# A change to a kernel

A Trainium2 kernel in raw Bass. Each change is traced through the code before it is run; then its result is given, and at the end why.

## The inputs

From the reference program:

~~~python
kernel_name = 'mk_xattn_ffn_d4_seqx_r8_d59ff1'
~~~

The reference program's inputs, by name, type and shape:

~~~text
x: float32 [4, 256, 128]
ctx_1024: float32 [4, 64, 128]
fside_SxS2_0: float32 [256, 64]
mask_BxS_bf1: bool [4, 256]
L0_xattn_Wq: float32 [128, 128]
L0_xattn_Wk: float32 [128, 128]
L0_xattn_Wv: float32 [128, 128]
L0_xattn_Wo: float32 [128, 128]
L0_ffn_Wr: float32 [128, 8]
L0_ffn_W1: float32 [8, 128, 512]
L0_ffn_W2: float32 [8, 512, 128]
L1_xattn_fm_w: float32 [8, 8]
L1_xattn_fm_b: float32 [8]
L1_xattn_fc_w: float32 [128, 256]
L1_xattn_fc_b: float32 [128]
L1_ffn_gate_w: float32 [16, 128]
L1_ffn_Wg: float32 [16, 512, 128]
L1_ffn_Wu: float32 [16, 512, 128]
L1_ffn_Wd: float32 [16, 128, 512]
L1_ffn_Sg: float32 [256, 128]
L1_ffn_Su: float32 [256, 128]
L1_ffn_Sd: float32 [128, 256]
L2_xattn_W_q: float32 [128, 128]
L2_xattn_W_k: float32 [128, 128]
L2_xattn_W_v: float32 [128, 128]
L2_xattn_W_o: float32 [128, 128]
L2_ffn_Wr: float32 [128, 16]
L2_ffn_Wg: float32 [16, 128, 64]
L2_ffn_Wu: float32 [16, 128, 64]
L2_ffn_Wd: float32 [16, 64, 128]
L2_ffn_Sg: float32 [128, 128]
L2_ffn_Su: float32 [128, 128]
L2_ffn_Sd: float32 [128, 128]
L3_xattn_Wq: float32 [16, 128, 64]
L3_xattn_Wk: float32 [16, 128, 64]
L3_xattn_Wv: float32 [16, 128, 64]
L3_xattn_Wo: float32 [1024, 128]
L3_ffn_router_w: float32 [8, 128]
L3_ffn_gate_w: float32 [8, 352, 128]
L3_ffn_up_w: float32 [8, 352, 128]
L3_ffn_down_w: float32 [8, 128, 352]
~~~

## The kernel

This version passes the check below. Parts that the changes do not touch are left out, as marked.

~~~python
import math
from contextlib import ExitStack
import concourse.bass as bass
from concourse import mybir
ALU = mybir.AluOpType
ACT = mybir.ActivationFunctionType
AX = mybir.AxisListType
F32 = mybir.dt.float32
BF16 = mybir.dt.bfloat16
I32 = mybir.dt.int32
U8 = mybir.dt.uint8
P = 128
D = 128
TOK = 1024
T = TOK // P
B = 4
KEYS = 64
BK = B * KEYS
H = 16
PAIRS = H // 2
HALF = TOK // 2
EPS = 1e-5
ND = [8, 16, 8, 64]
SCALE = [8 ** -0.5, 128 ** -0.5, 8 ** -0.5, 64 ** -0.5]
CLIP = 50.0
E = [8, 16, 16, 8]
CAP = [320, 128]
CREDIT = 2
N_SUB = 8
DIGITS = 10
W_COLS = [512 + 512, 3 * 512, 3 * 128]
# ... lines 32 to 37 stand in the diff
    with ExitStack() as ctx:
        def sb(name, shape, dt=F32):
            return ctx.enter_context(nc.sbuf_tensor(name, shape, dt))
        sems = {}
        def S(name):
            if name not in sems:
                sems[name] = ctx.enter_context(nc.semaphore(name.replace(" ", "_")))
            return sems[name]
        bank = [ctx.enter_context(nc.psum_tensor(f"bank{i}", [P, 512], F32)) for i in range(8)]
        x = sb("x", [P, T, D])
        xn = sb("xn", [P, T, D])
        xnT = sb("xnT", [P, TOK])
        st6 = sb("st6", [P, T, 6])
        mv = sb("mv", [P, T, 2])
        ve = sb("ve", [P, T])
        rstd = sb("rstd", [P, T])
        neghalf = sb("neghalf", [P, T])
        ident = sb("ident", [P, P])
        hm8 = sb("hm8", [P, 16])
        hm16 = sb("hm16", [P, 8])
        hm64 = sb("hm64", [P, 2])
        iota_row = sb("iota_row", [P, P])
        iota_col = sb("iota_col", [P, 1])
        chan_i = sb("chan_i", [P, 1], I32)
        sgn_i = sb("sgn_i", [P, 1], I32)
        sgn = sb("sgn", [P, 1])
        mod16 = sb("mod16", [P, 1])
        mod8_i = sb("mod8_i", [P, 1], I32)
        rev = sb("rev", [P, 16])
        zero_bf = sb("zero_bf", [P, 512], BF16)
        ones_row = sb("ones_row", [1, P])
        ctx_sb = sb("ctx_sb", [P, BK])
        ctx_dup = sb("ctx_dup", [P, B, 2, KEYS])
        fside_sb = sb("fside_sb", [P, 2, KEYS])
        qm8 = sb("qm8", [P, T], U8)
        qm = sb("qm", [P, T])
        aw0_sb = sb("aw0_sb", [P, 4, D])
        aw1_sb = sb("aw1_sb", [P, 2, D])
        aw2_sb = sb("aw2_sb", [P, 4, D])
        wbig = sb("wbig", [P, 4 * WMAX + 4 * 8 * D])
        wring = wbig[:, 0:4 * WMAX].rearrange("p (u n) -> p u n", u=4)
        aw3_sb = wbig[:, 4 * WMAX:4 * WMAX + 4 * 8 * D].rearrange("p (a c d) -> p a c d", a=4, c=8)
        w3 = wbig[:, 0:8 * F3_UNIT]
        fmrep = sb("fmrep", [P, 9])
        fm2 = sb("fm2", [P, 2, 8, 2, 8])
        fmb_all = sb("fmb_all", [P, 8])
        bias_col = sb("bias_col", [P, 1])
        fcb_row = sb("fcb_row", [1, D])
        A = sb("A", [P, B, H, KEYS])
        Vb = sb("Vb", [P, B * PAIRS * 128])
        projT = sb("projT", [P, 2, BK])
        kblk = sb("kblk", [P, 2, TOK])
        xa = sb("xa", [P, 2, D])
        xaT = sb("xaT", [P, 2, P])
        lg = sb("lg", [P, 2, H, KEYS])
        pr = sb("pr", [P, 2, H, KEYS])
        mx = sb("mx", [P, 2, H])
        rden = sb("rden", [P, 2, H])
        rden2 = sb("rden2", [P, 2, H])
        PT = sb("PT", [P, 2, 2, 512])
        on = sb("on", [P, 2, 256])
        onT = sb("onT", [P, 2, 256])
        hm4 = sb("hm4", [P, 4])
        wqT = sb("wqT", [P, D])
        ones2 = sb("ones2", [P, 2, 32])
        table_try = sb("table_try", [P, 1])
        kb0 = kblk[:, 1, :].rearrange("p (b j k) -> p b j k", b=B, j=4)
        A_flat = A[:, :, :, :].rearrange("p b h k -> p (b h k)")
        kb2 = wring[:, 3, 0:1024].rearrange("p (b r s k) -> p b r s k", b=B, r=2, s=2)
        xb2 = wring[:, 2, 1024:1536].rearrange("p (j k d) -> p j k d", j=2, k=2)
        xbT2 = wring[:, 3, 1024:1536].rearrange("p (j q) -> p j q", j=2)
        qT2 = PT[:, 0, 0, :].rearrange("p (j q) -> p j q", j=2)
        rd2 = PT[:, 0, 1, :].rearrange("p (j q) -> p j q", j=2)
        ob2 = PT[:, 1, 0, :].rearrange("p (j q) -> p j q", j=2)
        kb1 = A_flat[:, 2048:4096].rearrange("p (c b j k) -> p c b j k", c=2, b=B, j=4)
        bias4 = sb("bias4", [P, 4])
        kT3 = kblk[:, 1, :].rearrange("p (i n) -> p i n", i=4)
        A3 = A[:, :, :, :].rearrange("p b (q c s) k -> p q s c b k", q=4, c=2)
        qf1 = kblk[:, 0, :].rearrange("p (j c q) -> p j c q", j=2, c=2)
        xbT1 = kblk[:, 1, 0:512].rearrange("p (j q) -> p j q", j=2)
        mxT1 = kblk[:, 1, 512:1024].rearrange("p (j q) -> p j q", j=2)
        rd1 = PT[:, 0, 0, :].rearrange("p (c q) -> p c q", c=2)
        ob1 = PT[:, 0, 1, :].rearrange("p (c q) -> p c q", c=2), PT[:, 1, 0, :].rearrange("p (c q) -> p c q", c=2)
        xb1 = PT[:, 1, 1, :].rearrange("p (j k d) -> p j k d", j=2, k=2)
        sel4 = sb("sel4", [P, 4])
        mx1 = sb("mx1", [P, 2, 4, 32])
        less = sb("less", [P, 2, 2, KEYS])
        ones1 = sb("ones1", [P, 2, 16])
        vb1 = wring[:, 3, 0:1024].rearrange("p (b c s n) -> p b c s n", b=B, c=PAIRS, s=2)
        vb2 = wring[:, 2, 0:1024].rearrange("p (b j r n) -> p b j r n", b=B, j=4, r=2)
        pe2 = [v[:, :, :, :].rearrange("p j h k -> p (j h k)").rearrange("p (i n) -> p i n", i=4) for v in (lg, pr)]
        wr_sb = [sb(f"wr{i}_sb", [P, E[i]]) for i in range(4)]
        rl = sb("rl", [P, T * 16])
        rp = sb("rp", [P, T * 16])
        rq = sb("rq", [P, T * 16])
        rk = sb("rk", [P, T * 16])
        r1 = sb("r1", [P, T * 16])
        r2 = sb("r2", [P, T * 16])
        rm = sb("rm", [P, T])
        rr = sb("rr", [P, T])
        ones_bf = sb("ones_bf", [P, P], BF16)
        tri_bf = sb("tri_bf", [P, P], BF16)
        kstep = sb("kstep", [P, DIGITS, 8], I32)
        best = sb("best", [P, 2, 16, 8])
        cand = sb("cand", [P, 16, 8], I32)
        ind = sb("ind", [P, T, 16 * 7], BF16)
        above = sb("above", [P, P], BF16)
        tied = sb("tied", [P, P], BF16)
        taken = sb("taken", [P, P], BF16)
        room = sb("room", [P, 16])
        fits = sb("fits", [P, P])
        slotc = sb("slotc", [P, P])
        sg = sb("sg", [P, 2, 512])
        hh = PT[:, :, :, :].rearrange("p a b n -> p (a b) n")
        yT = sb("yT", [P, 2, 512])
        sh1_sb = sb("sh1_sb", [P, 6, P])
        sh2_sb = sb("sh2_sb", [P, 3, P])
# ... lines 155 to 161 stand in the diff
        tok8 = sb("tok8", [P, 1])
        tok16 = sb("tok16", [P, 1])
        tile_no = sb("tile_no", [P, T])
        tile_p1 = sb("tile_p1", [P, T])
        row8 = sb("row8", [P, 8])
        lg_bf = lg[:, :, :, :].bitcast(BF16).rearrange("p j h k -> p j (h k)")
        kblk_bf = kblk[:, :, :].bitcast(BF16)
        small = [v.rearrange("p (t e c) -> p t e c", t=T, e=e) for v, e in ((kblk_bf[:, 1, 0:T * 8 * 16], 8), (lg_bf[:, 0, 0:T * P], 16))]
        large = [v.rearrange("p (t e c) -> p t e c", t=T, e=e) for v, e in ((kblk_bf[:, 0, 0:T * 8 * 24], 8), (kblk_bf[:, 0, :], 16))]
        b_num = lg_bf[:, 1, :].rearrange("p (t s k e c) -> p t s k e c", t=T, s=2, k=2, e=4)
        a_num = [v.rearrange("p (t e c) -> p t e c", t=T, e=16) for v in (kblk_bf[:, 1, 0:T * P], lg_bf[:, 1, 0:T * P])]
        own = sb("own", [P, 16, 16])
        tok_ab = sb("tok_ab", [P, 16])
        spread = sb("spread", [P, 8, 16])
        idx = sb("idx", [P, 16], I32)
        second = sb("second", [P, T * 8])
        tile_of = sb("tile_of", [P, T * 8])
        odd64 = sb("odd64", [P, 8])
        of_four = sb("of_four", [96, 4])
        of_block = sb("of_block", [96, 10])
        own0 = sb("own0", [96, 4, 4, 16])
        tok_ab0 = sb("tok_ab0", [96, 2, 16])
        spread0 = sb("spread0", [96, 2, 8, 16])
        empty = sb("empty", [P, 20])
        to_row = sb("to_row", [P, 20], I32)
        from_row = sb("from_row", [P, 20], I32)
        row_lo = sb("row_lo", [P, 20], I32)
        xgr0 = A_flat[:, 0:15 * (D + 8)].rearrange("p (b c) -> p b c", b=15)
        xgr0_last = kblk[:, 1, 0:5 * (D + 8)].rearrange("p (b c) -> p b c", b=5)
        def gathered0(rows, b, cols):
            return xgr0[rows, b, cols] if b < 15 else xgr0_last[rows, b - 15, cols]
        xgT0 = pr[:, :, :, :].rearrange("p j h k -> p (j h k)")[:, 0:10 * P].rearrange("p (j n) -> p j n", j=2)
        yT0 = sb("yT0", [P, 5 * P])
        eo0 = sb("eo0", [P, 10, P])
        ysum = lg[:, :, :, :].rearrange("p j h k -> p (j h k)").rearrange("p (c t d) -> p c t d", c=2, t=T)
        ident_bf = sb("ident_bf", [P, P], BF16)
        pair_of = sb("pair_of", [48, 8, 2, 64], BF16)
        gparts = sb("gparts", [P, T, 48], BF16)
        gT3 = sb("gT3", [48, TOK], BF16)
        pair_id = kblk[0:48, 0, :].rearrange("p (u s m) -> p u s m", u=8, s=2)
        rowd = nc.dram_tensor("rows1", (TOK, D + 16), F32, kind="Internal").ap()
        rowd0 = nc.dram_tensor("rows0", (TOK, D + 8), F32, kind="Internal").ap()
        yd = nc.dram_tensor("choices0", (2 * TOK, D), F32, kind="Internal").ap()
        xd = nc.dram_tensor("residual1", (TOK, D), F32, kind="Internal").ap()
        xd_odd = nc.dram_tensor("residual1_odd", (TOK, D), F32, kind="Internal").ap()
        rowd3 = nc.dram_tensor("rows3", (TOK, 2 * D), F32, kind="Internal").ap()
        slots = Vb[:, 0:BLOCKS * 2 * D].rearrange("p (b c) -> p b c", b=BLOCKS)
        rowpad = sb("rowpad", [P, D])
        yrows = lg[:, :, :, :].rearrange("p j h k -> p (j h k)")[:, 0:BLOCKS * P].rearrange("p (b d) -> p b d", b=BLOCKS)
        h3 = hh[:, 0:2, 0:3 * P]
        hT3 = pr[:, :, :, :].rearrange("p j h k -> p j (h k)")[:, :, 0:3 * P]
        x3T = xaT
        oh_bf = sb("oh_bf", [P, T * 8], BF16)
        k128 = sb("k128", [P, 8])
        blk_row = sb("blk_row", [P, BLOCKS])
        more = sb("more", [P, BLOCKS * 8])
        in_block = kblk_bf[:, 0, 0:T * P].rearrange("p (t r) -> p t r", t=T)
        num3 = kblk_bf[:, 1, 0:T * 2 * BLOCKS].rearrange("p (t k b) -> p t k b", t=T, k=2)
        of_slot = sb("of_slot", [P, T])
        nblk = sb("nblk", [P, 8])
        upto = sb("upto", [P, 8])
        first = sb("first", [P, 8])
        zrow8 = sb("zrow8", [P, 8])
        ebf = sb("ebf", [P, BLOCKS])
        eoff = sb("eoff", [P, BLOCKS], I32)
# ... lines 227 to 252 left out
        def _(sp):
# ... lines 254 to 298 left out
            rowd_t = rowd.rearrange("(p t) c -> p t c", p=P)
# ... lines 300 to 336 left out
        def _(pool):
# ... lines 338 to 343 left out
            chain(pool.memset(ident[:, :], 0.0))
            chain(pool.affine_select(out=ident[:, :], in_=ident[:, :], compare_op=ALU.not_equal, fill=1.0,
# ... lines 346 to 352 left out
            def later_constants():
# ... lines 354 to 370 left out
                chain(pool.memset(mx1[:, :, :, :], 0.0))
                chain(pool.memset(ones1[:, :, :], 0.0))
                for half in range(2):
                    chain(pool.memset(ones1[64 * half:64 * half + 64, half, :], 1.0))
                chain(pool.memset(ones2[:, :, :], 0.0))
                for r in range(2):
                    for half in range(2):
                        c0 = 16 * r + 8 * half
                        chain(pool.memset(ones2[64 * half:64 * half + 64, r, c0:c0 + 8], 1.0))
                for m, nd in ((hm16, 16), (hm64, 64)):
                    nh = P // nd
                    chain(pool.memset(m[:, :], 1.0))
                    chain(pool.affine_select(out=m[:, :], in_=m[:, :], compare_op=ALU.is_ge, fill=0.0,
                                             base=0, pattern=[[-nd, nh]], channel_multiplier=1))
                    chain(pool.affine_select(out=m[:, :], in_=m[:, :], compare_op=ALU.is_ge, fill=0.0,
                                             base=nd - 1, pattern=[[nd, nh]], channel_multiplier=-1))
                chain(pool.iota(iota_row[:, :], pattern=[[1, P]], base=0, channel_multiplier=0,
                          allow_small_or_imprecise_dtypes=True))
                chain(pool.iota(iota_col[:, :], pattern=[[1, 1]], base=0, channel_multiplier=1,
                          allow_small_or_imprecise_dtypes=True))
                chain(pool.iota(rev[:, :], pattern=[[-1, 16]], base=16, channel_multiplier=0,
                          allow_small_or_imprecise_dtypes=True))
                chain(pool.iota(chan_i[:, :], pattern=[[1, 1]], base=0, channel_multiplier=1))
                chain(pool.iota(kstep[:, :, :], pattern=[[0, DIGITS], [1, 8]], base=0, channel_multiplier=0))
                chain(pool.tensor_copy(ident_bf[:, :], ident[:, :]))
                pool.iota(pair_id, pattern=[[2, 8], [1, 2], [0, 64]], base=0, channel_multiplier=0,
                          allow_small_or_imprecise_dtypes=True).then_inc(S("const"), 1)
            def rsqrt(n):
                for h in range(2 if n in BY_HALVES else 1):
                    tiles = slice(4 * h, 4 * h + 4) if n in BY_HALVES else slice(0, T)
                    pool.wait_ge(S("ln_var"), ln_count(n, h))
                    pool.tensor_tensor(out=rstd[:, tiles], in0=ve[:, tiles], in1=neghalf[:, tiles], op=ALU.pow).then_inc(S("ln_rstd"), 1)
                    pool.wait_ge(S("ln_rstd"), ln_count(n, h))
            def clear_values(layer):
                n = ND[layer]
                v = vview(layer)
                if layer:
                    pool.wait_ge(S("x_down"), 32)
                    pool.memset(wring[:, 3, 0:1024], 0.0).then_inc(S("vclear"), 1)
                    pool.wait_ge(S("vclear"), EARLIER["vclear"][layer] + 1)
                    return
                chain(pool.memset(wring[:, 3, 0:B * H * (n + 1)], 0.0))
                chain(pool.memset(v[0:64, :, :, 0, n:n + 1], 1.0))
                pool.memset(v[64:128, :, :, 1, n:n + 1], 1.0).then_inc(S("vclear"), 1)
                pool.wait_ge(S("vclear"), EARLIER["vclear"][layer] + 1)
            def experts0():
                pool.wait_ge(S("rows_in"), 32)
                pool.wait_ge(S("padded"), 32)
                pool.wait_ge(S("idx"), 1)
                def gather(p, k):
                    pool.indirect_dma_start(gathered0(slice(0, P), 5 * p + k, slice(0, D + 8)), None, rowd0,
                                            bass.IndirectOffsetOnAxis(from_row[:, 5 * p + k:5 * p + k + 1], 0)
                                            ).then_inc(S(f"gathered{2 * p + k // 3}"), 16)
                def scatter(p, k):
                    pool.wait_ge(S("eo"), 5 * p + k + 1)
                    pool.indirect_dma_start(yd, bass.IndirectOffsetOnAxis(to_row[:, 5 * p + k:5 * p + k + 1], 0),
                                            eo0[:, 5 * (p % 2) + k, :], None, bounds_check=2 * TOK - 1, oob_is_err=False
                                            ).then_inc(S(f"sent{p % 2}"), 16)
                for p in range(4):
                    for k in range(5):
                        gather(p, k)
                for p in range(4):
                    for k in range(5):
                        scatter(p, k)
            def experts1():
# ... lines 436 to 442 stand in the diff
                    if e >= 2:
                        pool.wait_ge(S(f"sent{e % 2}"), 160 + 16 * (e // 2))
                    pool.indirect_dma_start(xd_odd if e % 2 else xd, bass.IndirectOffsetOnAxis(idx[:, e:e + 1], 0), eo[:, e % 3, :], None,
                                            compute_op=ALU.add).then_inc(S(f"sent{e % 2}"), 16)
                for e in range(4):
# ... lines 448 to 456 stand in the diff
                    pool.memset(wring[:, 2, 0:1024], 0.0).then_inc(S("vclear"), 1)
                    rsqrt(4)
                elif layer == 0:
                    clear_values(0)
                    rsqrt(0)
                    later_constants()
                elif layer in attn_layers:
                    if layer != 3:
                        clear_values(layer)
                    rsqrt(2 * layer)
                    if layer == 3:
                        def normalise(t, j, g):
                            pool.wait_ge(S("pden"), t + 1)
                            pool.tensor_tensor(out=pr[:, j], in0=pr[:, j],
                                               in1=rden[:, j, :].unsqueeze(2).broadcast_to([P, H, KEYS]),
                                               op=ALU.mult).then_inc(S("pnorm"), 1)
                            pool.wait_ge(S("pnorm"), t + 1)
                        for t in range(T):
                            normalise(t, t % 2, None)
                if layer in route_layers():
                    rsqrt(2 * layer + 1)
                if layer == 0:
                    experts0()
                if layer == 1:
                    experts1()
            def experts3():
                pool.wait_ge(S("rows_in"), 96)
                pool.wait_ge(S("idx"), 3)
                def gather(b):
                    pool.indirect_dma_start(slots[:, b, :], None, rowd3, bass.IndirectOffsetOnAxis(from_row[:, b:b + 1], 0)
                                            ).then_inc(S(f"gathered{b % 8}"), 16)
                for b in range(8):
                    gather(b)
                pool.wait_ge(S("pos"), 1)
                for b in range(BLOCKS):
                    if b + 8 < BLOCKS:
                        pool.wait_ge(S("x_T"), 24 + b + 1)
                        gather(b + 8)
                    pool.wait_ge(S("eo"), 36 + b + 1)
                    pool.indirect_dma_start(out, bass.IndirectOffsetOnAxis(to_row[:, b:b + 1], 0), yrows[:, b, :], None,
                                            bounds_check=TOK - 1, oob_is_err=False).then_inc(S("out_done"), 16)
            experts3()
        @block.tensor
        def _(pe):
            def keys0(half):
                pe.wait_ge(S("kblk"), half + 1)
                for i in range(4):
                    rows0 = slice(32 * i, 32 * i + 32)
                    if half:
                        pe.wait_ge(S("a_sb") if i < 2 else S("kblk"), i + 1)
                    pe.matmul(bank[4 + i][:, :], aw0_sb[rows0, 0, :], kblk[rows0, 1, half * 512:(half + 1) * 512],
                              start=True, stop=True).then_inc(S("kmm"), 1)
            def prep(layer):
                nd = ND[layer]
                if layer:
                    pe.wait_ge(S("banks_free"), layer)
                if layer == 2:
                    pe.wait_ge(S("aw2_in"), 32)
                    pe.matmul(bank[0][:, 0:BK], aw2_sb[:, 1, :], ctx_sb[:, :], start=True, stop=True).then_inc(S("proj"), 1)
                    pe.transpose(bank[2][:, 0:D], aw2_sb[:, 0, :], ident[:, :]).then_inc(S("wqT_mm"), 1)
                    for b in range(B):
                        mm = pe.matmul(bank[1][:, b * D:(b + 1) * D], ctx_dup[:, b].rearrange("p s k -> p (s k)"), aw2_sb[:, 2, :],
                                       start=True, stop=True)
                    mm.then_inc(S("vproj"), 1)
# ... lines 521 to 567 left out
            def keys3():
# ... lines 569 to 585 left out
                pe.wait_ge(S("eo"), 36)
# ... lines 587 to 592 left out
            def attention(layer):
# ... lines 594 to 602 left out
                def turn_x(g, j):
                    pe.wait_ge(S("at_lg"), g + 1)
                    pe.wait_ge(S("at_xn"), g + 3)
                    pe.transpose(bank[2 * j][:, 0:P], xa[:, j, :], ident[:, :]).then_inc(S("at_xT"), 1)
# ... lines 607 to 612 left out
                def turn(g, j):
# ... lines 614 to 617 left out
                    for half in range(2):
                        pe.wait_ge(S("at_ptc"), 2 * g + 3 + half)
                        for q in range(4):
                            c = 4 * half + q
                            mm = pe.transpose(bank[4 + half][:, q * P:(q + 1) * P],
                                              pr[:, j, 2 * c:2 * c + 2, :].rearrange("p h k -> p (h k)"), ident[:, :])
# ... lines 624 to 638 left out
                def turn_out(g, j):
                    pe.wait_ge(S("at_on"), g + 3)
                    for c in range(nd // 8):
                        mm = pe.transpose(bank[6 + j][:, c * P:(c + 1) * P], on[:, j, c * P:(c + 1) * P], ident[:, :])
# ... lines 643 to 667 left out
            def attention1():
# ... lines 669 to 673 left out
                def query(b):
                    if b:
                        pe.wait_ge(S("mxT1"), b)
                    for k in range(2):
                        pe.wait_ge(S("xb2"), 2 * b + k + 1)
                        mm = pe.transpose(bank[4][:, k * P:(k + 1) * P], xb1[:, b % 2, k, :], ident[:, :])
# ... lines 680 to 697 left out
                def turn_max(b):
                    pe.wait_ge(S("mx1"), 4 * b + 4)
                    for k in range(2):
                        mm = pe.transpose(bank[4][:, k * P:(k + 1) * P], mx1[:, k].rearrange("p i g -> p (i g)"), ident[:, :])
# ... lines 702 to 773 left out
            def attention2():
                pe.wait_ge(S("wqT"), 1)
                keys3()
                def turn(b):
                    if b >= 1:
                        pe.wait_ge(S("xbT2"), 4 + b)
                    for k in range(2):
                        pe.wait_ge(S("xb2"), 8 + 2 * b + k + 1)
                        mm = pe.transpose(bank[4][:, k * P:(k + 1) * P], xb2[:, b % 2, k, :], ident[:, :])
# ... lines 783 to 848 left out
            def normed(layer):
                for t in range(T):
                    pe.wait_ge(S("f_xn"), T * layer + t + 1)
                    mm = pe.transpose(bank[t // 4][:, (t % 4) * P:(t % 4 + 1) * P], xn[:, t, :], ident[:, :])
# ... lines 853 to 893 left out
            def experts0():
# ... lines 895 to 908 left out
                def turn_in(p, blocks):
                    if p:
                        pe.wait_ge(S("x_Tc"), 2 * p)
                    for k in blocks:
                        if k % 3 == 0:
                            pe.wait_ge(S(f"gathered{2 * p + k // 3}"), (3 - k // 3) * 16)
                        mm = pe.transpose(bank[2 + k // 3][:, (k % 3) * P:(k % 3 + 1) * P], gathered0(slice(0, P), 5 * p + k, slice(0, D)), ident[:, :])
                        if k % 2 == 0 and k:
                            mm.then_inc(S("x_T"), 1)
# ... lines 918 to 934 left out
                def turn_out(e):
                    pe.wait_ge(S("yT0"), e + 1)
                    p, blocks = e // 2, ((0, 1), (2, 3, 4))[e % 2]
                    if p:
                        pe.wait_ge(S("eo"), 5 * (p - 1) + blocks[-1] + 1)
                    for i, k in enumerate(blocks):
                        mm = pe.transpose(bank[4 + e % 2][:, i * P:(i + 1) * P], yT0[:, k * P:(k + 1) * P], ident[:, :])
# ... lines 942 to 998 left out
            def turn_sums(c):
                pe.wait_ge(S("f_yT"), c + 1)
                for t in range(4 * c, 4 * c + 4):
                    mm = pe.transpose(bank[c][:, (t % 4) * P:(t % 4 + 1) * P],
                                      yT[:, c, (t % 4) * P:(t % 4 + 1) * P], ident[:, :])
                mm.then_inc(S("f_out"), 1)
            def experts3():
# ... lines 1006 to 1023 left out
                def turn_in(b):
# ... lines 1025 to 1028 left out
                    pe.transpose(bank[b % 2][:, 0:P], slots[:, b, 0:P], ident[:, :]).then_inc(S("x_T"), 1)
                def up(b):
# ... lines 1031 to 1033 left out
                    pe.matmul(bank[2 + b % 2][:, 0:F3_I], x3T[:, b % 2, :], w3[:, bass.ds(base[b], F3_I)], start=True, stop=True)
                    if b >= 2:
                        pe.wait_ge(S("x_h"), 48 + b - 1)
                    pe.matmul(bank[4 + b % 2][:, 0:F3_I], x3T[:, b % 2, :], w3[:, bass.ds(base[b] + F3_I, F3_I)],
                              start=True, stop=True).then_inc(S("x_up"), 1)
                def turn_hidden(b):
# ... lines 1040 to 1042 left out
                    for m in range(3):
                        mm = pe.transpose(bank[6][:, m * P:(m + 1) * P], h3[:, b % 2, m * P:(m + 1) * P], ident[:, :])
                    mm.then_inc(S("x_hT"), 1)
                def down(b):
                    pe.wait_ge(S("x_hTc"), b + 1)
                    if b:
                        pe.wait_ge(S("eo"), 36 + b)
                    for m in range(3):
                        mm = pe.matmul(bank[7][:, 0:D], hT3[:, b % 2, m * P:(m + 1) * P],
                                       w3[:, bass.ds(base[b] + (2 * F3_I + m * P), D)], start=(m == 0), stop=(m == 2))
                    mm.then_inc(S("x_down"), 1)
                turn_in(0)
                up(0)
                turn_in(1)
                for b in range(BLOCKS):
                    turn_hidden(b)
                    if b + 1 < BLOCKS:
                        up(b + 1)
                    if b + 2 < BLOCKS:
                        turn_in(b + 2)
                    down(b)
            def shared1():
                def up(s, which):
                    m, n = s % 2, s // 2
                    if s >= 2:
                        pe.wait_ge(S("sg1") if which == 0 else S("h1"), s - 1)
                    mm = pe.matmul(bank[2 * m + which][:, :], sh1_sb[:, 2 * which + m, :], xnT[:, n * 512:(n + 1) * 512], start=True, stop=True)
                    if which == 1:
                        mm.then_inc(S("gu1"), 1)
                def down(t):
                    pe.wait_ge(S("h1"), 2 * (t // 4) + 2)
                    for m in range(2):
                        mm = pe.matmul(bank[6 + t // 4][:, (t % 4) * P:(t % 4 + 1) * P],
                                       hh[:, 2 * (t // 4) + m, (t % 4) * P:(t % 4 + 1) * P], sh1_sb[:, 4 + m, :],
                                       start=(m == 0), stop=(m == 1), skip_group_check=True)
                    if t % 4 == 3:
                        mm.then_inc(S("down1"), 1)
                return up, down
            def shared1_first():
                up, down = shared1()
                pe.wait_ge(S("sh_in"), 32)
                up(0, 0)
                up(0, 1)
            def shared1_beside(i):
                up, down = shared1()
                if i < 6:
                    up(1 + i // 2, i % 2)
                else:
                    down(2 * i - 12)
                    down(2 * i - 11)
            def experts1():
                out = bank[5][:, 0:256]
                def ab(v, t):
                    return v[:, t].rearrange("p e c -> p (e c)")
                pe.wait_ge(S("large"), 2)
                pe.wait_ge(S("a_p"), 1)
                for t in range(T):
                    pe.matmul(out, ab(a_num[0], t), ab(large[1], t), start=(t == 0), stop=False)
                pe.wait_ge(S("num_t"), 2)
                for t in range(T):
                    mm = pe.matmul(out, ab(a_num[1], t), ab(large[1], t), start=False, stop=(t == T - 1))
                mm.then_inc(S("tok_mm"), 1)
                pe.wait_ge(S("spread"), 2)
                pe.matmul(bank[4][:, 0:16], spread[:, :, :].rearrange("p a b -> p (a b)"), hm8[:, :], start=True, stop=True
                          ).then_inc(S("idx_mm"), 1)
                keep_busy(8, 0)
# ... lines 1109 to 1115 stand in the diff
                    if e >= 2:
                        pe.wait_ge(S("x_sg"), e - 1)
                    for m in range(4):
                        mm = pe.matmul(bank[e % 2][:, m * P:(m + 1) * P], wring[:, e % 4, m * P:(m + 1) * P], xgT[:, e % 2, :],
                                       start=True, stop=True)
                    mm.then_inc(S("x_gate"), 1)
                    if e >= 2:
                        pe.wait_ge(S("x_h"), 32 + e - 1)
                    for m in range(4):
                        mm = pe.matmul(bank[2 + e % 2][:, m * P:(m + 1) * P], wring[:, e % 4, 512 + m * P:512 + (m + 1) * P], xgT[:, e % 2, :],
                                       start=True, stop=True)
                    mm.then_inc(S("x_up"), 1)
                def down_x(e):
                    pe.wait_ge(S("x_h"), 32 + e + 1)
                    if e >= 2:
                        pe.wait_ge(S("eo"), 20 + e - 1)
                    for m in range(4):
                        mm = pe.matmul(bank[6 + e % 2][:, 0:D], hh[:, e % 2, m * P:(m + 1) * P],
                                       wring[:, e % 4, 1024 + m * P:1024 + (m + 1) * P], start=(m == 0), stop=(m == 3))
                    mm.then_inc(S("x_down"), 1)
                turn_in(0)
                up_x(0)
                turn_in(1)
                for e in range(16):
                    if e + 1 < 16:
                        up_x(e + 1)
                    if e + 2 < 16:
                        turn_in(e + 2)
                    down_x(e)
            pe.wait_ge(S("const"), 1)
            for layer in range(4):
                if layer in attn_layers:
                    prep(layer)
                    attention2() if layer == 2 else attention1() if layer == 1 else attention(layer)
                if layer in route_layers():
                    pe.wait_ge(S("const"), 2)
                    keep_busy(8, 3)
                    pe.wait_ge(S("banks_free_a"), layer + 1)
                    normed(layer)
                    if layer == 0:
                        values3_first()
                    if layer == 1:
                        shared1_first()
                    if layer < 2:
                        search(layer)
                    if layer == 0:
                        experts0()
                    elif layer == 1:
                        experts1()
                    elif layer == 2:
                        experts2()
                    else:
                        experts3()
        @block.scalar
        def _(act):
            def copy(dst, src):
                return act.activation(dst, src, ACT.Copy)
            def keys0(half, groups):
                for i in groups:
                    act.wait_ge(S("kmm"), 4 * half + i + 1)
                    copy(A[:, 2 * half:2 * half + 2, 4 * i:4 * i + 4, :],
                         bank[4 + i][:, :].rearrange("p (b j k) -> p b j k", b=2, j=4)).then_inc(S("a_sb"), 1)
            def values0():
                act.wait_ge(S("vclear"), 1)
# ... lines 1180 to 1347 left out
            def experts0():
# ... lines 1349 to 1352 left out
                def turned_in(p, i):
                    act.wait_ge(S("x_T"), 2 * p + i + 1)
# ... lines 1355 to 1369 left out
            def experts1():
# ... lines 1371 to 1380 left out
                def turned_in(e):
                    act.wait_ge(S("x_T"), 8 + e + 1)
# ... lines 1383 to 1401 left out
            def experts3():
                act.activation(table_try[:, :], neghalf[:, 0:1], ACT.Silu)
                def turned_in(b):
                    act.wait_ge(S("x_T"), 24 + b + 1)
# ... lines 1406 to 1452 left out
        def _(dve):
# ... lines 1454 to 1491 left out
            def setup():
# ... lines 1493 to 1518 left out
                chain(dve.tensor_reduce(sel4[:, :], ident[:, :].rearrange("p (i g) -> p g i", i=4)[:, 0:4, :], AX.X, ALU.add))
# ... lines 1520 to 1544 left out
            def attention(layer):
# ... lines 1546 to 1549 left out
                def norm_x(g, j, t):
# ... lines 1551 to 1553 left out
                    dve.tensor_scalar(xa[:, j, :], x[:, t, :], mv[:, t, 0:1], rstd[:, bass.ds(t, 1)], ALU.subtract,
# ... lines 1555 to 1782 left out
            def index_lists(layer):
# ... lines 1784 to 1791 left out
                if layer == 0:
# ... lines 1793 to 1813 left out
                    dve.tensor_tensor(from_row[:, :], from_row[:, :], row_lo[:, :], ALU.bitwise_or).then_inc(S("idx"), 1)
# ... lines 1815 to 1827 left out
                dve.tensor_scalar(idx[:, :], bank[4][:, 0:16], -1.0, None, ALU.add).then_inc(S("idx"), 1)
            def places():
# ... lines 1830 to 1864 left out
                dve.tensor_scalar(from_row[:, 0:BLOCKS], to_row[:, 0:BLOCKS], TOK - 1, None, ALU.bitwise_and).then_inc(S("idx"), 1)
# ... lines 1866 to 1915 left out
                    chain(dve.tensor_tensor(fits[:, 0:n], fits[:, 0:n], above[:, 0:n], ALU.add))
                    dve.tensor_tensor(taken[:, 0:n], fits[:, 0:n], r1[:, 0:n], ALU.mult).then_inc(S("taken"), 1)
                    dve.wait_ge(S("slot_ranks"), 1)
                    chain(dve.tensor_tensor(ev(fits, 0), bank[5][:, 0:n].rearrange("p (t e) -> p t e", t=T),
                                            odd64[:, :].unsqueeze(1).broadcast_to([P, T, 8]), ALU.add))
                    chain(dve.tensor_tensor(fits[:, 0:n], fits[:, 0:n], taken[:, 0:n], ALU.mult))
                else:
                    dve.tensor_tensor(taken[:, 0:n], fits[:, 0:n], above[:, 0:n], ALU.add).then_inc(S("taken"), 1)
                    dve.wait_ge(S("slot_ranks"), 2)
                    chain(dve.tensor_tensor(fits[:, 0:n], bank[5][:, 0:n], taken[:, 0:n], ALU.mult))
                chain(dve.tensor_scalar(slotc[:, 0:n], fits[:, 0:n], -1.0, None, ALU.add))
            def product(layer, q, s, k):
                dve.wait_ge(S(f"down{layer}"), q + 1)
                dve.wait_ge(S(f"sg{layer}"), q + 1)
                r = s % 2
                dve.tensor_tensor(hh[0:k, r, :], bank[2 * r + 1][0:k, :], sg[0:k, r, :], ALU.mult).then_inc(S(f"h{layer}"), 1)
            def gated_product(q):
                r = q % 2
                dve.wait_ge(S("down2"), q + 1)
                dve.wait_ge(S("sg2"), q + 1)
                dve.tensor_tensor(hh[:, 2 + r, :], bank[4 + r][:, :], sg[:, r, :], ALU.mult).then_inc(S("hg"), 1)
                dve.wait_ge(S("hg"), q - 1)
                dve.tensor_tensor(hh[:, r, :], bank[2 * r + 1][:, :], hh[:, 2 + r, :], ALU.mult).then_inc(S("h2"), 1)
            def experts0():
                def gate(k, p, rows, e, src, last=True):
                    dst = eo0[rows, 5 * (p % 2) + k, :]
                    ins = dve.tensor_scalar(dst, src[rows, :], gathered0(rows, 5 * p + k, slice(D + e, D + e + 1)), None, ALU.mult)
                    if last:
                        ins.then_inc(S("eo"), 1)
                for e in range(8):
                    p = e // 2
                    dve.wait_ge(S("x_down"), 4 * e + 4)
                    if p:
                        dve.wait_ge(S("y0_T"), 2 * p)
                    dve.tensor_copy(yT0[:, (e % 2) * CAP[0]:(e % 2 + 1) * CAP[0]], bank[6 + e % 2][:, 0:CAP[0]]).then_inc(S("yT0"), 1)
                    if e % 2 == 0:
                        if p >= 2:
                            dve.wait_ge(S(f"sent{p % 2}"), (p // 2) * 5 * 16)
                        dve.wait_ge(S("y0_T"), 2 * p + 1)
                        gate(0, p, slice(0, P), e, bank[4][:, 0:P])
                        gate(1, p, slice(0, P), e, bank[4][:, P:2 * P])
                        continue
                    dve.wait_ge(S("y0_T"), 2 * p + 2)
                    gate(2, p, slice(0, 64), e - 1, bank[5][:, 0:P], last=False)
                    gate(2, p, slice(64, P), e, bank[5][:, 0:P])
                    gate(3, p, slice(0, P), e, bank[5][:, P:2 * P])
                    gate(4, p, slice(0, P), e, bank[5][:, 2 * P:3 * P])
                dve.wait_ge(S("eo"), 20)
            def add_choices(h):
                dve.wait_ge(S(f"y_in{h}"), 16)
                for c in range(2):
                    chain(dve.tensor_tensor(x[:, 4 * h:4 * h + 4, :], ysum[:, c, 4 * h:4 * h + 4, :], x[:, 4 * h:4 * h + 4, :], ALU.add))
            def add_outputs1(h):
                dve.wait_ge(S(("x_in", "x_back")[h]), 48)
                half = slice(4 * h, 4 * h + 4)
                chain(dve.tensor_tensor(x[:, half, :], x[:, half, :], ysum[:, 0, half, :], ALU.add))
            def experts1():
                def hidden(e):
                    dve.wait_ge(S("x_sg"), e + 1)
                    dve.wait_ge(S("x_up"), 32 + e + 1)
                    if e >= 2:
                        dve.wait_ge(S("x_down"), 32 + e - 1)
                    dve.tensor_tensor(hh[:, e % 2, :], bank[2 + e % 2][:, :], sg[:, e % 2, :], ALU.mult).then_inc(S("x_h"), 1)
                def finish(e):
# ... lines 1980 to 1986 stand in the diff
                for e in range(16):
                    if e + 1 < 16:
                        hidden(e + 1)
                    finish(e)
            def experts2():
                for s in range(2):
                    product(2, s, s, P)
                for q in range(2, 18):
                    gated_product(q)
            def experts3():
                chain(dve.memset(h3[:, 0, F3_I:], 0.0))
                chain(dve.memset(h3[:, 1, F3_I:], 0.0))
                def hidden(b):
                    dve.wait_ge(S("x_sg"), 16 + b + 1)
                    if b >= 2:
                        dve.wait_ge(S("x_hT"), b - 1)
                    dve.tensor_tensor(h3[:, b % 2, 0:F3_I], bank[4 + b % 2][:, 0:F3_I], sg[:, b % 2, 0:F3_I], ALU.mult
                                      ).then_inc(S("x_h"), 1)
                def finish(b):
                    dve.wait_ge(S("x_down"), 48 + b + 1)
                    dve.tensor_tensor(yrows[:, b, :], bank[7][:, 0:D], slots[:, b, P:2 * P], ALU.add).then_inc(S("eo"), 1)
                hidden(0)
                for b in range(BLOCKS):
                    if b + 1 < BLOCKS:
                        hidden(b + 1)
                    finish(b)
            def add_out(layer):
                for c in range(2):
                    dve.wait_ge(S("f_out"), c + 1)
                    ins = dve.tensor_tensor(x[:, 4 * c:4 * c + 4, :], bank[c][:, :].rearrange("p (t d) -> p t d", t=4),
                                            x[:, 4 * c:4 * c + 4, :], ALU.add)
                    chain(ins)
                    if c == 0:
                        half_stats(0)
                        half_variances(0)
            for name in ("at_lg", "at_xn", "at_xT", "at_xTc", "at_p", "at_res", "at_on", "at_ot", "at_otc",
                         "h2", "down2"):
                dve.sem_inc(S(name), CREDIT)
            dve.sem_inc(S("at_ptc"), 4)
            dve.wait_ge(S("const"), 1)
            dve.tensor_reduce(hm4[:, :], hm8[:, :].rearrange("p (i j) -> p j i", i=4), AX.X, ALU.add).then_inc(S("hm4"), 1)
            for h, landed in enumerate(("x_in", "x_back")):
                dve.wait_ge(S(landed), 16)
                half_stats(h)
            for layer in range(4):
                if layer in attn_layers:
                    if layer in (1, 2):
                        if layer == 2:
                            values2()
                        add_half = add_choices if layer == 1 else add_outputs1
                        add_half(0)
                        half_stats(0)
                        half_variances(0)
                        add_half(1)
                    elif layer == 0:
                        variances(0)
                    attention2() if layer == 2 else attention1() if layer == 1 else attention(layer)
                    dve.sem_inc(S("attn_done"), 1)
                    dve.sem_inc(S("banks_free_a"), 1)
                if layer in route_layers():
                    variances(2 * layer + 1)
                    route(layer)
                    [experts0, experts1, experts2, experts3][layer]()
                    if layer == 2:
# ... lines 2051 to 2110 left out
~~~

## The check

Each version is built for the chip and then run in the instruction-level simulator with its race detector on. The run must end, and the outputs must be finite and agree with the reference within bounds. A version can fail by a data race, a semaphore race, a deadlock, NaN or inf, wrong values, a read of memory that it has not written, or a refusal by the build. The simulator fills memory that was never written with NaN and refuses most reads of bytes that still belong to an earlier tile.

## Change 1, to the kernel above

~~~diff
--- before.py
+++ after.py
@@ -32,6 +32,7 @@
 F3_I = 352
 F3_UNIT = 2 * F3_I + 3 * 128
 BLOCKS = 15
+XGR = 6
 WMAX = 3 * 512
 def build(nc, x_in, ctxT, fside, qmask, aw0, aw1, fmT, fmb, fcb, aw2, aw3,
           wr0, wr1, wr2, wr3, fw0, fw1, fw2, fw3, sh1, sh2, out):
@@ -155,7 +156,7 @@
         pres = sb("pres", [P, T, 16])
         xgT = sb("xgT", [P, 2, P])
         eo = sb("eo", [P, 3, P])
-        xgr = sb("xgr", [P, 4, D + 16])
+        xgr = sb("xgr", [P, XGR, D + 16])
         sl_i = sb("sl_i", [P, 3, P], I32)
         num_i = sb("num_i", [P, 24], I32)
         tok_p1 = sb("tok_p1", [P, 1])
@@ -436,7 +437,7 @@
                 pool.wait_ge(S("rows_in"), 64)
                 pool.wait_ge(S("idx"), 2)
                 def gather(e):
-                    pool.indirect_dma_start(xgr[:, e % 4, :], None, rowd, bass.IndirectOffsetOnAxis(idx[:, e:e + 1], 0)
+                    pool.indirect_dma_start(xgr[:, e % XGR, :], None, rowd, bass.IndirectOffsetOnAxis(idx[:, e:e + 1], 0)
                                             ).then_inc(S(f"gathered{e % 4}"), 16)
                 def scatter_add(e):
                     pool.wait_ge(S("eo"), 20 + e + 1)
@@ -448,9 +449,9 @@
                     gather(e)
                 pool.wait_ge(S("x_stored"), 16)
                 for e in range(16):
-                    scatter_add(e)
                     if e + 4 < 16:
                         gather(e + 4)
+                    scatter_add(e)
             for layer in range(4):
                 if layer == 2:
                     pool.wait_ge(S("x_down"), 32 + 16)
@@ -1109,7 +1110,7 @@
                 def turn_in(e):
                     pe.wait_ge(S(f"gathered{e % 4}"), 16 * (3 - e % 2) + 16 * (e // 4 + 1))
                     pe.wait_ge(S("x_Tc"), 8 + e)
-                    pe.transpose(bank[4][:, 0:P], xgr[:, e % 4, 0:D], ident[:, :]).then_inc(S("x_T"), 1)
+                    pe.transpose(bank[4][:, 0:P], xgr[:, e % XGR, 0:D], ident[:, :]).then_inc(S("x_T"), 1)
                 def up_x(e):
                     pe.wait_ge(S(f"w_in{e % 4}"), 16 * (LOADS[1][e % 4] + e // 4 + 1))
                     pe.wait_ge(S("x_Tc"), 8 + e + 1)
@@ -1980,7 +1981,7 @@
                     dve.wait_ge(S("x_down"), 32 + e + 1)
                     if e >= 3:
                         dve.wait_ge(S(f"sent{(e - 3) % 2}"), 160 + 16 * ((e - 3) // 2 + 1))
-                    dve.tensor_scalar(eo[:, e % 3, :], bank[6 + e % 2][:, 0:D], xgr[:, e % 4, D + e:D + e + 1], None, ALU.mult
+                    dve.tensor_scalar(eo[:, e % 3, :], bank[6 + e % 2][:, 0:D], xgr[:, e % XGR, D + e:D + e + 1], None, ALU.mult
                                       ).then_inc(S("eo"), 1)
                 add_shared1()
                 hidden(0)
~~~

### Trace

1. Hunks in order.
 - New constant `XGR = 6`.
 - `xgr` grows from 4 to 6 slots of `D + 16` = 144 fp32, adding 2 × 576 = 1152 bytes per partition.
 - Pool `gather(e)` writes slot `e % XGR`; its semaphore stays `gathered{e % 4}`.
 - The Pool loop now issues `gather(e + 4)` before `scatter_add(e)`.
 - PE `turn_in` reads slot `e % XGR`.
 - DVE `finish` reads the gate column from slot `e % XGR`.

2. Space and legality. The growth is 1152 bytes; with part of the allocations left out, the total cannot be formed. The operands keep their shapes, memories and engines: a gather into SBUF, a PE transpose from SBUF, and a `[P, 1]` scalar for VectorE. XGR is a module constant defined before `build`. Nothing here is refused on the printed lines.

3. Do all three users agree on the slot? Expert 0 uses slot 0, 5 uses 5, 6 uses 0, 9 uses 3 and 15 uses 3. Writer, transpose and gate read all take `e % XGR`, and each of the 16 experts is gathered once: 0 to 3 first, then 4 to 15 at e = 0 to 11. No slot is read under another name.

4. Can a gather overwrite a slot still being read? `gather(e + 4)` replaces expert e − 2.
 - At e = 0 and e = 1, gathers 4 and 5 take the fresh slots 4 and 5.
 - At e = 2, gather 6 takes slot 0. Pool has already run `scatter_add(1)`, whose `pool.wait_ge(S("eo"), 20 + e + 1)` is 22, so finish 0 and finish 1 are done.
 - At e = 11, gather 15 takes slot 3 from expert 9; `scatter_add(10)` waited for eo ≥ 31, so finish(9), the tenth, is past.
 The transpose of the old rows precedes that finish through x_Tc, x_up, x_h and x_down. The memory reuse closes on the eo wait of the previous trip.

5. Is each `gathered` semaphore still used by one gather at a time? The ring of semaphores is still 4 long, so gathers e and e + 4 share one. Formerly `scatter_add(e)` preceded `gather(e + 4)`: its wait eo ≥ 21 + e required finish(e), hence turn_in(e), hence the complete arrival of gather(e). That wait now follows the gather, leaving the previous trip's eo ≥ 20 + e.

6. For e ≥ 1 the weaker wait may be enough. At e = 1, eo ≥ 21 means finish(0), which waited for `x_down` 33, which is down_x(0). PE order is turn_in(0), up_x(0), turn_in(1), then up_x(1), turn_in(2), down_x(0). So turn_in(1) has passed its wait before gather 5 is issued. Middle trip e = 6: eo ≥ 26 means down_x(5), after turn_in(7); gather 10 is safe on gathered2. Last, e = 11: down_x(10) follows turn_in(12). These close.

7. Trip e = 0 has no previous scatter. Pool issues gathers 0, 1, 2, 3, then `pool.wait_ge(S("x_stored"), 16)`, then gather 4. Gathers 0 and 4 both increment gathered0. From experts0, p = 0 with k = 0, 1, 2 left 3 × 16 = 48 there. turn_in(0) waits for 16 × 3 + 16 × 1 = 64, and turn_in(4) for 80. If both gathers are in flight, 64 can be reached by, say, 10 increments of gather 0 and 6 of gather 4.

8. Does something order gather 0's completion before gather 4's issue? Pool itself never waits on gathered0. Issue order on the queue does not help: the Trainium skill, on DMA bandwidth and descriptors, says the 16 engines finish independently and that two DMAs in flight on one semaphore can let a wait pass before the earlier one has landed. The `x_stored` increment is in lines left out. By its name it concerns the residual store that scatter-adds into `xd` need; the printed chain has `add_shared1()` before `hidden(0)`, and no printed line makes it depend on turn_in(0) or gather 0. So the wait at 64 can be met by different increments.

9. Consequence and remaining places. PE could transpose slot 0 with partitions still in flight, a data hazard that follows from the same cause. The moved gather adds no wait, so no cycle arises. `sent` counts and `eo` slots are untouched, and scatter order is unchanged.

10. Weighing. The six-slot ring is sound; the four-semaphore ring is not sound for the first early gather. The shared count on gathered0 exists structurally, whatever the timing, and is met at turn_in(0). The forecast is a semaphore race on gathered0, with the unseen producer of `x_stored` as the remaining doubt.

Verdict before the run: it fails with a semaphore race (chance of passing: 10 in 100).

### Result

The version failed with a semaphore race.

~~~text
SemaphoreRace: Pool (I-439) increments semaphore 134:gathered0 from 64 to 80 and is not ordered after PE (I-2053)'s wait for it >= 64, which can be met by Pool (I-426) (incremented it to 64) and also by this update: on hardware the wait may pass after either.
~~~

## Trying a fix

Steps 7 and 8 found this: PE (I-2053) is `turn_in(0)` waiting for 16 × 3 + 16 = 64, Pool (I-426) is gather 0, and Pool (I-439) is gather 4, taking gathered0 to 80. Gather 4 must be ordered after gather 0's arrival; one Pool wait supplies that and keeps every count.

~~~diff
--- before.py
+++ after.py
@@ -449,4 +449,5 @@
                     gather(e)
                 pool.wait_ge(S("x_stored"), 16)
+                pool.wait_ge(S("gathered0"), 64)
                 for e in range(16):
                     if e + 4 < 16:
~~~

Pool issues gather 4 only after gathered0 reached 64, so its increment follows those that `turn_in(0)` counts. Later early gathers stay ordered by eo ≥ 20 + e, which implies that `turn_in(e)` has passed. The new wait needs only gather 0, already issued, so it closes no cycle; no count or buffer changes. The small doubt is a fault that the first message hid, in the left-out lines or in slot reuse. Chance of passing: 93 in 100.

The patched version passed the check.

The run confirms that Pool's wait for gathered0 ≥ 64 orders gather 4 after gather 0 and that no second fault stood behind the first; the patched version was not run on a chip. It cures the fault: all 16 increments of gather 0 have arrived before gather 4 is issued. It gives up only the overlap of those two gathers. The six slots and the early issue order stay, and no other printed place needs mending.

## Why change 1 failed

A wait for a count is safe against a later increment that is ordered after the wait, or after the increments that the wait counted. The message shows that neither held. Before the change, `scatter_add(0)` with its eo wait of 21 stood before gather 4, which put the gather after the wait in `turn_in(0)`. The six-slot buffer separates the data, not the counts. The Trainium skill's page on DMA bandwidth and descriptors gives the harm: early completions of gather 4 can fill the count while gather 0 is still landing. A chip could be harmed (not run).

The trace in hindsight. The forecast before the run was right. Steps 5 and 7 decided it, and both hold: the old eo wait no longer stands before the gather, and e = 0 has no previous scatter. Step 6 confines the fault to e = 0, and the pass with a wait on gathered0 alone agrees.

Step 8 rested on left-out lines for the producer of `x_stored`; the result settles that it does not order gather 4 after the wait or after gather 0's arrival. The data hazard on slot 0 in step 9 was not reported by the run, and is absent from the patched version, where gather 0 has landed before gather 4 can add to the count.

To carry over. When a gather is moved ahead of a wait to prefetch deeper, check its completion semaphore as well as its buffer slot: if the ring of semaphores is not lengthened, each reuse still needs an order after the earlier wait on that semaphore or after the increments that it counts, and the first trip must be checked separately.
